# A change to a kernel

A Trainium2 kernel in raw Bass. Each change is traced through the code before it is run; then its result is given, and at the end why.

## The inputs

From the reference program:

~~~python
kernel_name = 'mk_gnn_preln_d1_gnn_r32_7c4d70'
_drawn_inputs = setup_inputs
def setup_inputs(seed: int=0):
    np.random.seed(seed)
    _w = jnp.asarray
    def _rec_inputs():
        import jax
        import jax.numpy as jnp
        _gk = jax.random.key(seed)
        x = -0.000202 + 1 * jax.random.normal(jax.random.fold_in(_gk, 1), (3125, 128), jnp.float32)
        _s = jax.random.randint(jax.random.fold_in(_gk, 2), (50000,), 0, 3125, jnp.int32)
        _d = jax.random.randint(jax.random.fold_in(_gk, 3), (50000,), 0, 3125, jnp.int32)
        _loop = jnp.arange(3125, dtype=jnp.int32)
        src = jnp.concatenate([_s, _d, _loop])
        dst = jnp.concatenate([_d, _s, _loop])
        _o = jnp.argsort(dst, stable=True)
        src = src[_o]
        dst = dst[_o]
        edge_attr_3 = -3.57403e-05 + 0.999761 * jax.random.normal(jax.random.fold_in(_gk, 12), (103125, 3), jnp.float32)
        return (x, src, dst, edge_attr_3)
    x, src, dst, edge_attr_3 = _rec_inputs()
    def _L0_gnn_setup():
        import jax, jax.numpy as jnp
        import numpy as np
        N_NODES = 50000
        N_EDGES = 50000
        IN_FEAT = 128
        INTER_DIM = 128
        OUT_FEAT = 128
        EDGE_DIM = 3
        LEAKY_SLOPE = 0.01
        key = jax.random.key(seed)
        k = jax.random.split(key, 7)
        h = jax.random.normal(k[0], (N_NODES, IN_FEAT), dtype=jnp.float32)
        edge_w = jax.random.normal(k[1], (N_EDGES, EDGE_DIM), dtype=jnp.float32)
        W1 = jax.random.normal(k[2], (INTER_DIM, IN_FEAT + EDGE_DIM), dtype=jnp.float32) * 0.1
        W2 = jax.random.normal(k[3], (OUT_FEAT, IN_FEAT + INTER_DIM), dtype=jnp.float32) * 0.1
        b2 = jax.random.normal(k[4], (OUT_FEAT,), dtype=jnp.float32) * 0.01
        src = jax.random.randint(k[5], (N_EDGES,), 0, N_NODES, dtype=jnp.int64) if jax.config.jax_enable_x64 else jax.random.randint(k[5], (N_EDGES,), 0, N_NODES, dtype=jnp.int32)
        dst = jax.random.randint(k[6], (N_EDGES,), 0, N_NODES, dtype=src.dtype)
        return {'h': h, 'edge_w': edge_w, 'W1': W1, 'W2': W2, 'b2': b2, 'src': src, 'dst': dst}
    _L0_gnn_all = _L0_gnn_setup()
    _L0_gnn_in = {k: v for k, v in _L0_gnn_all.items() if k in ('W1', 'W2', 'b2')}
    del _L0_gnn_all
    return {'x': x, 'src': src, 'dst': dst, 'edge_attr_3': edge_attr_3, 'L0_gnn_W1': _L0_gnn_in['W1'], 'L0_gnn_W2': _L0_gnn_in['W2'], 'L0_gnn_b2': _L0_gnn_in['b2']}
def setup_inputs(seed=0):
    import zlib
    import numpy as np
    out = dict(_drawn_inputs(seed))
    spreads = {}
    factors = {'edge_attr_3': 4.252, 'L0_gnn_b2': 8.0}
    for name, (base, spread) in spreads.items():
        noise = np.random.default_rng([zlib.crc32(name.encode()), seed]).standard_normal(out[name].shape)
        drawn = base * np.exp(spread * noise) if base else spread * noise
        out[name] = jnp.asarray(drawn.astype(out[name].dtype))
    for name, factor in factors.items():
        out[name] = (out[name] * factor).astype(out[name].dtype)
    return out
~~~

## The kernel

This version passes the check below. Lines that stand in the diff are not repeated here, as marked.

~~~python
import numpy as np
P = 128
NODES, EDGES, EDIM = 3125, 103125, 3
F = 128
SLOPE, EPS = 0.01, 1e-5
TPG = 8
GROUP = TPG * P
GROUPS = -(-EDGES // GROUP)
DMA_TILES = TPG - 1
LAST_STAGED = GROUPS + 1
KE = TPG * EDIM
TILES = -(-NODES // P)
FULL = NODES // P
REST = NODES - FULL * P
TPC = 5
CHUNKS = TILES // TPC
NPAD = TILES * P
WIN = 64
SHIFT = 6
assert NPAD >= NODES + 1 + WIN - 1
BANK = 512
SLOT_CREDIT = 2
def build(nc, x, src_cols, src_last, dst_cols, dst_rows, edge_rows, w1a, w1b, w2a, w2b, b2, proj, src_narrow, out):
    import concourse.bass as bass
    from concourse import mybir
    from contextlib import ExitStack
    fp32, bf16, i32, i16 = mybir.dt.float32, mybir.dt.bfloat16, mybir.dt.int32, mybir.dt.int16
    ALU, ACT, AX = mybir.AluOpType, mybir.ActivationFunctionType, mybir.AxisListType
    ds = bass.ds
    with ExitStack() as ctx:
        def sb(name, shape, dt=fp32):
            return ctx.enter_context(nc.sbuf_tensor(name, shape, dt))
        def sem(name):
            return ctx.enter_context(nc.semaphore(name))
        x_sb = sb("x_sb", [P, TILES, F])
        norm = sb("norm", [P, TILES, F])
        h_t = sb("h_t", [F, NPAD])
        p_sb = sb("p_sb", [P, TILES, F])
        u_sb = sb("u_sb", [P, TILES, F])
        stats = sb("stats", [P, TILES, 6])
        mv = sb("mv", [P, TILES, 2])
        std = sb("std", [P, TILES])
# ... lines 43 to 53 stand in the diff
        dst_f = sb("dst_f", [P, GROUPS * TPG])
        dst_g = sb("dst_g", [GROUPS, GROUP], i32)
        span = sb("span", [GROUPS, 2], i32)
        trips = sb("trips", [GROUPS, 2], i32)
        meta = sb("meta", [1, GROUPS, 2], i32)
        columns = sb("columns", [P, NPAD])
        idx = sb("idx", [P, 2, TPG], i32)
        ring = sb("ring", [P, 2, TPG, F])
        edge_t = sb("edge_t", [KE, 2, P])
        t_sb = sb("t_sb", [P, 2, TPG, F])
        t_rest = sb("t_rest", [P, 2, TPG, F])
        t_low = sb("t_low", [P, 2, TPG, F], bf16)
        hot = sb("hot", [P, 2, TPG, WIN], bf16)
        hot_x = sb("hot_x", [P, TPG, WIN], bf16)
        ones_b = sb("ones_b", [P, P], bf16)
        sums = sb("sums", [F, 2, NPAD])
        last_i = sb("last_i", [GROUPS, P], i32)
        last_n = sb("last_n", [GROUPS, P], i16)
        src_all = sb("src_all", [P, 2, P], i16)
        node_of = sb("node_of", [P, TILES, P], i16)
        hot_t = sb("hot_t", [P, 2, TILES, P], bf16)
# ... lines 75 to 82 stand in the diff
        flat = ps[:, :, :].rearrange("p b c -> p (b c)")
        edge_ps = flat[:, 0:DMA_TILES * F]
        last_ps = [ps[:, 2, 0:F], ps[:, 3, 0:F]]
        sum_ps = [flat[:, 4 * BANK:4 * BANK + 2 * WIN], flat[:, 5 * BANK:5 * BANK + 2 * WIN]]
        sum_x = flat[:, 4 * BANK + 2 * P:4 * BANK + 2 * P + 2 * WIN]
        low_ps = flat[:, 6 * BANK:8 * BANK]
# ... lines 89 to 103 stand in the diff
        parts0, rest1, parts1, parts2 = sem("parts0"), sem("rest1"), sem("parts1"), sem("parts2")
        staged = sem("staged")
        pool_tick = sem("pool_tick")
        gathered = [sem("gathered0"), sem("gathered1")]
        edge_in = [sem("edge_in0"), sem("edge_in1")]
        src_all_in = [sem("src_all_in0"), sem("src_all_in1")]
        edge_done, filled, picked, last_filled, hott_ready = (
            sem("edge_done"), sem("filled"), sem("picked"), sem("last_filled"), sem("hott_ready"))
        low_done, t_ready, rest_ready, parts_ready, hot_ready = (
            sem("low_done"), sem("t_ready"), sem("rest_ready"), sem("parts_ready"), sem("hot_ready"))
# ... lines 114 to 120 stand in the diff
        x_rows = x[0:FULL * P, :].rearrange("(t p) f -> p t f", p=P)
        @block.sync
        def _(sp):
            for c in range(CHUNKS):
                t1 = min((c + 1) * TPC, FULL)
# ... lines 126 to 140 stand in the diff
            def load_sources(g, s):
# ... lines 142 to 147 stand in the diff
                sp.wait_ge(hott_ready, g - 1)
                load_sources(g, s)
            with sp.Fori(1, (GROUPS - 1) // 2) as i:
                for s in range(2):
                    load_group(i * 2 + s, s)
            load_group(GROUPS - 1, 0)
            for c in range(CHUNKS):
                sp.wait_ge(fin_done, c + 1)
                t1 = min((c + 1) * TPC, FULL)
                sp.dma_start(out_rows[:, c * TPC:t1, :], res[:, c * TPC:t1, :]).then_inc(out_done, 16)
            sp.dma_start(out[FULL * P:NODES, :], res[0:REST, FULL, :]).then_inc(out_done, 16)
            sp.wait_ge(out_done, 16 * (CHUNKS + 1))
# ... lines 160 to 175 stand in the diff
            pool.wait_ge(proj_out, 16 * CHUNKS)
            def gather(g, s):
                pool.wait_ge(staged, g + 1)
                pool.sem_inc(pool_tick, 1)
                pool.wait_ge(filled, g + 1)
                pool.sem_inc(pool_tick, 1)
                for t in range(DMA_TILES):
                    nc.gpsimd.indirect_dma_start(
                        ring[:, s, t, :], None, proj,
                        bass.IndirectOffsetOnAxis(ap=idx[:, s, t:t + 1], axis=0),
                        compute_op=ALU.add).then_inc(gathered[s], 16)
            gather(0, 0)
            gather(1, 1)
            with pool.Fori(1, (GROUPS - 1) // 2) as i:
                for s in range(2):
                    gather(i * 2 + s, s)
# ... lines 192 to 220 stand in the diff
                               edge_ps).then_inc(filled, 1)
            def fill_last(g, s):
                act.wait_ge(picked, g + 1)
                nc.scalar.copy(ring[:, s, DMA_TILES, :], last_ps[s]).then_inc(last_filled, 1)
            def low(g, s, uses):
                act.wait_ge(last_filled, g + 1)
                act.wait_ge(gathered[s], uses * 16 * DMA_TILES)
                if not (isinstance(g, int) and g == 0):
                    act.wait_ge(t_ready, g)
                nc.scalar.mul(low_ps, ring[:, s].rearrange("p t f -> p (t f)"), SLOPE).then_inc(low_done, 1)
            def refill(g, s):
                act.wait_ge(t_ready, g - 1)
                fill(g, s)
# ... lines 234 to 252 stand in the diff
                low(i * 2 + 2, 0, i + 2)
# ... lines 254 to 259 stand in the diff
                tiles = slice(c * TPC, (c + 1) * TPC)
                dve.wait_ge(std_done, c + 1)
                nc.vector.reciprocal(rstd[:, tiles], std[:, tiles]).then_inc(rstd_done, 1)
                dve.wait_ge(rstd_done, c + 1)
                for t in range(c * TPC, (c + 1) * TPC):
                    nc.vector.tensor_scalar(norm[:, t, :], x_sb[:, t, :], mv[:, t, 0:1], rstd[:, t:t + 1],
                                            ALU.subtract, ALU.mult).then_inc(norm_done, 1)
            for c in range(CHUNKS):
                dve.wait_ge(x_in[c], 32 if c == CHUNKS - 1 else 16)
                for t in range(c * TPC, (c + 1) * TPC):
                    nc.vector.bn_stats(stats[:, t, :], x_sb[:, t, :]).then_inc(stats_done, 1)
                dve.wait_ge(stats_done, (c + 1) * TPC)
                for t in range(c * TPC, (c + 1) * TPC):
                    last = nc.vector.bn_aggr(mv[:, t, :], stats[:, t, :])
# ... lines 274 to 280 stand in the diff
            dve.wait_ge(span_done, 2)
            nc.vector.tensor_tensor(span[:, 0:1], span[:, 1:2], trips[:, 0:1], ALU.subtract).then_inc(dif_done, 1)
            dve.wait_ge(dif_done, 1)
# ... lines 284 to 294 stand in the diff
                    columns[:, ds(at, WIN)].unsqueeze(1).to_broadcast([P, TPG, WIN]), ALU.is_equal)
# ... lines 296 to 328 stand in the diff
                msgs, low = ring[:, s].rearrange("p t f -> p (t f)"), low_ps
                whole, rest, least = (a[:, s].rearrange("p t f -> p (t f)") for a in (t_sb, t_rest, t_low))
                dve.wait_ge(sums_ready, g + SLOT_CREDIT - 1)
                dve.wait_ge(low_done, g + 1)
                nc.vector.tensor_tensor(whole, msgs, low, ALU.max).then_inc(t_ready, 1)
                if restage:
                    stage(g + 2, s)
                dve.wait_ge(t_ready, g + 1)
                nc.vector.tensor_tensor(rest, whole, upper(whole), ALU.subtract).then_inc(rest_ready, 1)
                dve.wait_ge(rest_ready, g + 1)
                nc.vector.tensor_tensor(least, rest, upper(rest), ALU.subtract).then_inc(parts_ready, 1)
                if not first:
                    dve.wait_ge(sums_ready, g + SLOT_CREDIT)
                    dve.wait_ge(summed, g + SLOT_CREDIT - 1)
                    accumulate(sum_ps[1 - s], dve.snap(prev_reg, min_val=0, max_val=NODES)).then_inc(summed, 1)
                with dve.If(more > 0):
                    dve.reg_mov(at_reg, base)
                    with dve.Fori(0, more):
                        dve.reg_add(at_reg, at_reg, WIN)
                        at = dve.snap(at_reg, min_val=0, max_val=NODES)
                        dve.reg_add(extra_reg, extra_reg, 1)
                        extras = dve.snap(extra_reg)
                        one_hot(hot_x[:, :, :], g, at).then_inc(xhot_ready, 1)
                        dve.wait_ge(summed, g + SLOT_CREDIT)
                        dve.wait_ge(xsums_ready, extras)
                        accumulate(sum_x, at).then_inc(xsummed, 1)
                        dve.wait_ge(xsummed, extras)
                dve.reg_mov(prev_reg, base)
                if not last:
                    following = dve.value_load(meta[0:1, ds(g + 1, 1), 0], min_val=0, max_val=NODES)
                    if first:
                        one_hot(hot[:, 1 - s], g + 1, following).then_inc(hot_ready, 1)
                    else:
                        dve.wait_ge(sums_ready, g + SLOT_CREDIT)
                        one_hot(hot[:, 1 - s], g + 1, following).then_inc(hot_ready, 1)
                    dve.reg_mov(base_reg, following)
                if sources:
                    dve.wait_ge(picked, g + 2)
                    one_hot_sources(g + 3, 1 - s, uses)
            group(0, 0, 2, first=True)
            with dve.Fori(0, (GROUPS - 5) // 2) as i:
                group(i * 2 + 1, 1, i + 3)
                group(i * 2 + 2, 0, i + 3)
            group(GROUPS - 4, 1, (GROUPS + 1) // 2)
            group(GROUPS - 3, 0, 0, sources=False)
            group(GROUPS - 2, 1, 0, restage=False, sources=False)
            group(GROUPS - 1, 0, 0, restage=False, sources=False, last=True)
            dve.wait_ge(sums_ready, GROUPS + SLOT_CREDIT)
            dve.wait_ge(summed, GROUPS - 1 + SLOT_CREDIT)
            accumulate(sum_ps[(GROUPS - 1) % 2], dve.snap(base_reg, min_val=0, max_val=NODES)).then_inc(summed, 1)
            dve.wait_ge(degree_ps, 1)
# ... lines 380 to 401 stand in the diff
                    t = c * TPC + j
# ... lines 403 to 417 stand in the diff
                for lo, hi in ((0, BANK), (BANK, DMA_TILES * F)):
                    last = nc.tensor.matmul(edge_ps[:, lo:hi], edge_t[:, s, :], diag[:, lo:hi], start=True, stop=True)
                last.then_inc(edge_done, 1)
            def pick(s):
                for c in range(TILES):
                    for part in range(3):
# ... lines 424 to 448 stand in the diff
                for t in range(TPG):
                    parts = (upper(t_sb[:, s, t, :]), upper(t_rest[:, s, t, :]), t_low[:, s, t, :])
                    for n, part in enumerate(parts):
                        nc.tensor.matmul(dst[:, 0:WIN], part, one_hots[:, t, :],
                                         start=(t == 0 and n == 0), stop=(t == TPG - 1 and n == 2))
                for t in range(TPG):
                    last = nc.tensor.matmul(dst[:, WIN:2 * WIN], ones_b[:, :], one_hots[:, t, :],
                                            start=(t == 0), stop=(t == TPG - 1))
                return last
            extra_reg = pe.alloc_register("pe_extra_reg")
            pe.reg_mov(extra_reg, 0)
            def group(g, s):
                more = pe.value_load(meta[0:1, ds(g, 1), 1], min_val=0, max_val=NODES >> SHIFT)
                pe.wait_ge(summed, g + SLOT_CREDIT - 1)
                pe.wait_ge(hot_ready, g + 1)
                pe.wait_ge(parts_ready, g + 1)
                products(sum_ps[s], s, hot[:, s]).then_inc(sums_ready, 1)
                with pe.If(more > 0):
                    with pe.Fori(0, more):
                        pe.reg_add(extra_reg, extra_reg, 1)
                        extras = pe.snap(extra_reg)
                        pe.wait_ge(xhot_ready, extras)
                        products(sum_x, s, hot_x[:, :, :]).then_inc(xsums_ready, 1)
            def next_rows(g, s, uses):
                pe.wait_ge(filled, g)
                pe.wait_ge(last_filled, g - 1)
                pe.wait_ge(edge_in[s], uses * 16)
# ... lines 476 to 492 stand in the diff
                    pe.wait_ge(fin_done, c - 2)
                for j in range(TPC):
                    t = c * TPC + j
                    last = nc.tensor.matmul(wide[c % 3][:, j * P:(j + 1) * P], sums[:, 0, t * P:(t + 1) * P], w2b_sb[:, :],
                                            start=True, stop=True)
                last.then_inc(fin_ps, 1)
def kernel(x, src, dst, edge_attr_3, L0_gnn_W1, L0_gnn_W2, L0_gnn_b2):
    import concourse.bacc as bacc
    from concourse import mybir
    from concourse.bass_utils import run_bass_kernel_spmd
    x, src, dst, edge = (np.asarray(a) for a in (x, src, dst, edge_attr_3))
    w1, w2, b2 = (np.asarray(a) for a in (L0_gnn_W1, L0_gnn_W2, L0_gnn_b2))
    src_pad = np.zeros((LAST_STAGED + 1) * GROUP, src.dtype)
    src_pad[:EDGES] = src
    dst_pad = np.full(GROUPS * GROUP, NODES, dst.dtype)
    dst_pad[:EDGES] = dst
    edge_pad = np.zeros((GROUPS * GROUP, EDIM), edge.dtype)
    edge_pad[:EDGES] = edge
    arrays = {
        "x": x,
        "src_cols": np.ascontiguousarray(src_pad.reshape(-1, P).T),
        "src_last": np.ascontiguousarray(src_pad[:GROUPS * GROUP].reshape(GROUPS, TPG, P)[:, TPG - 1]),
        "dst_cols": np.ascontiguousarray(dst_pad.reshape(-1, P).T),
        "dst_rows": dst_pad.reshape(GROUPS, GROUP),
        "edge_rows": np.ascontiguousarray(edge_pad.reshape(GROUPS, TPG, P, EDIM).transpose(0, 1, 3, 2).reshape(GROUPS, KE, P)),
        "w1a": np.ascontiguousarray(w1[:, :F].T),
        "w1b": np.ascontiguousarray(w1[:, F:].T),
        "w2a": np.ascontiguousarray(w2[:, :F].T),
        "w2b": np.ascontiguousarray(w2[:, F:].T),
        "b2": b2.reshape(1, F),
    }
    nc = bacc.Bacc("TRN2", target_bir_lowering=False, num_devices=1)
    args = [nc.dram_tensor(k, a.shape, mybir.dt.from_np(a.dtype), kind="ExternalInput").ap() for k, a in arrays.items()]
    proj = nc.dram_tensor("proj", (NPAD, F), mybir.dt.float32, kind="Internal").ap()
    src_narrow = nc.dram_tensor("src_narrow", (GROUPS, P), mybir.dt.int16, kind="Internal").ap()
    out = nc.dram_tensor("out", (NODES, F), mybir.dt.float32, kind="ExternalOutput").ap()
    build(nc, *args, proj, src_narrow, out)
    result = run_bass_kernel_spmd(nc, [arrays], core_ids=[0])
    return result.results[0]["out"]
~~~

## The check

Each version is built for the chip and then run in the instruction-level simulator with its race detector on. The run must end, and the outputs must be finite and agree with the reference within bounds. A version can fail by a data race, a semaphore race, a deadlock, NaN or inf, wrong values, a read of memory that it has not written, or a refusal by the build. The simulator fills memory that was never written with NaN and refuses most reads of bytes that still belong to an earlier tile. The race detector takes semaphore waits and drains, with what follows from them, as order. Queue order serves between TensorE's matmuls and transposes, except in the row-tile case below; on another engine it does not order a compute instruction's write after an earlier compute instruction's read, whatever the distance. It also counts as data races, when nothing orders them, two engines on one PSUM bank and 32-partition quadrant, reads included; two matmuls from different row tiles of one tiling mode into one bank and quadrant; and two Pool instructions in which different Q7 cores both read or both write the same 16 partitions, the cores being counted from each operand's start partition. A wait on an engine's compute instruction covers its earlier compute instructions. Most reads of SBUF or PSUM bytes last written under another tensor's name are refused, padding included.

## Change 1, to the kernel above

~~~diff
--- before.py
+++ after.py
@@ -43,11 +43,10 @@
         rstd = sb("rstd", [P, TILES])
         eps = sb("eps", [P, 1])
         ident = sb("ident", [P, P])
-        ones = sb("ones", [P, P])
         w1a_sb = sb("w1a_sb", [F, F])
         w2a_sb = sb("w2a_sb", [F, F])
         w2b_sb = sb("w2b_sb", [F, F])
-        b2_sb = sb("b2_sb", [1, F])
+        b2_all = sb("b2_all", [P, F])
         w1b_diag = sb("w1b_diag", [KE, TPG, F])
         src_sb = sb("src_sb", [P, (LAST_STAGED + 1) * TPG], i32)
         dst_i = sb("dst_i", [P, GROUPS * TPG], i32)
@@ -75,8 +74,8 @@
         p_parts = sb("p_parts", [P, TILES, 3, F], bf16)
         degree = sb("degree", [P, TILES])
         inv_degree = sb("inv_degree", [P, TILES])
+        p_rest = norm
         res = norm
-        p_rest = norm
         def upper(a):
             return a.bitcast(bf16).rearrange("p (f h) -> p f h", h=2)[:, :, 1]
         ps = ctx.enter_context(nc.psum_tensor("ps", [P, 8, BANK], fp32))
@@ -89,15 +88,15 @@
         wide = [flat[:, 2 * b * BANK:2 * b * BANK + TPC * P] for b in range(4)]
         x_in = [sem(f"x_in{c}") for c in range(CHUNKS)]
         rest_zero = sem("rest_zero")
-        consts = sem("consts")
+        early, consts = sem("early"), sem("consts")
         diag_zero = sem("diag_zero")
-        w_in = sem("w_in")
+        w1_in, w2_in, b2_in = sem("w1_in"), sem("w2_in"), sem("b2_in")
         diag_in = sem("diag_in")
         src_in, dst_in, dstg_in = sem("src_in"), sem("dst_in"), sem("dstg_in")
         stats_done, mv_done, std_done, rstd_done = sem("stats_done"), sem("mv_done"), sem("std_done"), sem("rstd_done")
         norm_done, turned, h_done = sem("norm_done"), sem("turned"), sem("h_done")
         proj_ps, proj_sb, proj_out = sem("proj_ps"), sem("proj_sb"), sem("proj_out")
-        u_ps, u_done = sem("u_ps"), sem("u_done")
+        u_ps, u_done, u_biased = sem("u_ps"), sem("u_done"), sem("u_biased")
         span_done, dif_done, trips_done, meta_in, dstf_done = (
             sem("span_done"), sem("dif_done"), sem("trips_done"), sem("meta_in"), sem("dstf_done"))
         narrow_in, narrowed, narrow_out = sem("narrow_in"), sem("narrowed"), sem("narrow_out")
@@ -114,7 +113,9 @@
         sums_ready, summed = sem("sums_ready"), sem("summed")
         xhot_ready, xsums_ready, xsummed = sem("xhot_ready"), sem("xsums_ready"), sem("xsummed")
         degree_ps, degree_done, inv_done = sem("degree_ps"), sem("degree_done"), sem("inv_done")
-        fin_ps, fin_sum, fin_done, out_done = sem("fin_ps"), sem("fin_sum"), sem("fin_done"), sem("out_done")
+        fin_ps, fin_mean, fin_sum, fin_done, out_done = sem("fin_ps"), sem("fin_mean"), sem("fin_sum"), sem("fin_done"), sem("out_done")
+        U_STEPS = -(-TILES // 4)
+        U_FIRST = 4
         block = ctx.enter_context(nc.Block())
         proj_rows = proj.rearrange("(t p) f -> p t f", p=P)
         out_rows = out[0:FULL * P, :].rearrange("(t p) f -> p t f", p=P)
@@ -126,15 +127,15 @@
                 sp.dma_start(x_sb[:, c * TPC:t1, :], x_rows[:, c * TPC:t1, :]).then_inc(x_in[c], 16)
             sp.wait_ge(rest_zero, 1)
             sp.dma_start(x_sb[0:REST, FULL, :], x[FULL * P:NODES, :]).then_inc(x_in[CHUNKS - 1], 16)
+            sp.dma_start(last_i[:, :], src_last).then_inc(narrow_in, 16)
             sp.dma_start(src_sb[:, :], src_cols).then_inc(src_in, 16)
             for s in range(2):
                 sp.dma_start(edge_t[:, s, :], edge_rows[s]).then_inc(edge_in[s], 16)
-            sp.dma_start(last_i[:, :], src_last).then_inc(narrow_in, 16)
-            sp.wait_ge(trips_done, 2)
-            sp.dma_start(meta[:, :, :], trips[:, :]).then_inc(meta_in, 16)
-            for c in range(CHUNKS):
-                sp.wait_ge(proj_sb, c + 1)
-                sp.dma_start(proj_rows[:, c * TPC:(c + 1) * TPC, :], p_sb[:, c * TPC:(c + 1) * TPC, :]).then_inc(proj_out, 16)
+            sp.wait_ge(diag_zero, 1)
+            for t in range(TPG):
+                sp.dma_start(w1b_diag[t * EDIM:(t + 1) * EDIM, t, :], w1b).then_inc(diag_in, 16)
+            sp.dma_start(dst_g[:, :], dst_rows).then_inc(dstg_in, 16)
+            sp.dma_start(dst_i[:, :], dst_cols).then_inc(dst_in, 16)
             sp.wait_ge(narrowed, 1)
             sp.dma_start(src_narrow, last_n[:, :]).then_inc(narrow_out, 16)
             sp.wait_ge(narrow_out, 16)
@@ -142,6 +143,11 @@
                 sp.dma_start(src_all[:, s, :], src_narrow[ds(g, 1), :].to_broadcast([P, P])).then_inc(src_all_in[s], 16)
             load_sources(0, 0)
             load_sources(1, 1)
+            for c in range(CHUNKS):
+                sp.wait_ge(proj_sb, c + 1)
+                sp.dma_start(proj_rows[:, c * TPC:(c + 1) * TPC, :], p_sb[:, c * TPC:(c + 1) * TPC, :]).then_inc(proj_out, 16)
+            sp.wait_ge(trips_done, 2)
+            sp.dma_start(meta[:, :, :], trips[:, :]).then_inc(meta_in, 16)
             def load_group(g, s):
                 sp.wait_ge(edge_done, g - 1)
                 sp.dma_start(edge_t[:, s, :], edge_rows[ds(g, 1)].rearrange("a k e -> (a k) e")).then_inc(edge_in[s], 16)
@@ -160,16 +166,15 @@
         @block.gpsimd
         def _(pool):
             nc.gpsimd.memset(x_sb[:, FULL, :], 0.0).then_inc(rest_zero, 1)
-            nc.gpsimd.memset(eps[:, :], EPS).then_inc(consts, 1)
-            nc.gpsimd.memset(ident[:, :], 0.0).then_inc(consts, 1)
-            nc.gpsimd.memset(ones[:, :], 1.0).then_inc(consts, 1)
-            pool.wait_ge(consts, 3)
+            nc.gpsimd.memset(eps[:, :], EPS).then_inc(early, 1)
+            nc.gpsimd.memset(ident[:, :], 0.0).then_inc(early, 1)
+            pool.wait_ge(early, 2)
             nc.gpsimd.affine_select(out=ident[:, :], in_=ident[:, :], compare_op=ALU.not_equal, fill=1.0,
-                                    base=0, pattern=[[-1, P]], channel_multiplier=1).then_inc(consts, 1)
+                                    base=0, pattern=[[-1, P]], channel_multiplier=1).then_inc(early, 1)
             nc.gpsimd.memset(w1b_diag[:, :, :], 0.0).then_inc(diag_zero, 1)
+            nc.gpsimd.iota(node_of[:, :, :], pattern=[[P, TILES], [0, P]], base=0, channel_multiplier=1,
+                           allow_small_or_imprecise_dtypes=True).then_inc(consts, 1)
             nc.gpsimd.iota(columns[:, :], pattern=[[1, NPAD]], base=0, channel_multiplier=0,
-                           allow_small_or_imprecise_dtypes=True).then_inc(consts, 1)
-            nc.gpsimd.iota(node_of[:, :, :], pattern=[[P, TILES], [0, P]], base=0, channel_multiplier=1,
                            allow_small_or_imprecise_dtypes=True).then_inc(consts, 1)
             nc.gpsimd.memset(ones_b[:, :], 1.0).then_inc(consts, 1)
             nc.gpsimd.memset(sums[:, :, :], 0.0).then_inc(consts, 1)
@@ -192,29 +197,36 @@
             gather(GROUPS - 1, 0)
         @block.scalar
         def _(act):
-            def evacuate(c):
-                act.wait_ge(turned, c + 1)
-                nc.scalar.activation(h_t[:, c * TPC * P:(c + 1) * TPC * P], wide[c % 2], ACT.Relu).then_inc(h_done, 1)
-                act.wait_ge(proj_ps, c + 1)
-                nc.scalar.copy(p_sb[:, c * TPC:(c + 1) * TPC, :].rearrange("p t f -> p (t f)"), wide[2 + c % 2]).then_inc(proj_sb, 1)
-            for dst, source in ((w1a_sb, w1a), (w2a_sb, w2a), (w2b_sb, w2b)):
-                act.dma_start(dst[:, :], source).then_inc(w_in, 16)
-            act.dma_start(b2_sb[:, :], b2).then_inc(w_in, 16)
-            act.dma_start(dst_g[:, :], dst_rows).then_inc(dstg_in, 16)
-            act.dma_start(dst_i[:, :], dst_cols).then_inc(dst_in, 16)
-            act.wait_ge(diag_zero, 1)
-            for t in range(TPG):
-                act.dma_start(w1b_diag[t * EDIM:(t + 1) * EDIM, t, :], w1b).then_inc(diag_in, 16)
-            act.wait_ge(consts, 8)
-            for c in range(CHUNKS):
+            def inverse_std(c):
                 tiles = slice(c * TPC, (c + 1) * TPC)
                 act.wait_ge(mv_done, c + 1)
                 nc.scalar.activation(std[:, tiles], mv[:, tiles, 1], ACT.Sqrt, bias=eps[:, 0:1]).then_inc(std_done, 1)
+            act.dma_start(w1a_sb[:, :], w1a).then_inc(w1_in, 16)
+            act.wait_ge(early, 3)
+            inverse_std(0)
+            act.dma_start(w2a_sb[:, :], w2a).then_inc(w2_in, 16)
+            act.dma_start(w2b_sb[:, :], w2b).then_inc(w2_in, 16)
+            act.dma_start(b2_all[:, :], b2.to_broadcast([P, F])).then_inc(b2_in, 16)
+            inverse_std(1)
+            for c in range(CHUNKS + 1):
+                if c < CHUNKS:
+                    act.wait_ge(turned, c + 1)
+                    nc.scalar.activation(h_t[:, c * TPC * P:(c + 1) * TPC * P], wide[c % 2], ACT.Relu).then_inc(h_done, 1)
+                    if c + 2 < CHUNKS:
+                        inverse_std(c + 2)
+                    tiles = slice(c * TPC, (c + 1) * TPC)
+                    projected = wide[2 + c % 2].rearrange("p (t f) -> p t f", f=F)
+                    act.wait_ge(proj_ps, c + 1)
+                    nc.scalar.copy(p_sb[:, tiles, :], projected).then_inc(proj_sb, 1)
+                    nc.scalar.copy(p_parts[:, tiles, 0, :], projected).then_inc(parts0, 1)
                 if c >= 1:
-                    evacuate(c - 1)
-            evacuate(CHUNKS - 1)
-            def split_parts(which, source, done):
-                nc.scalar.copy(p_parts[:, :, which, :], source[:, :, :]).then_inc(done, 1)
+                    tiles = slice((c - 1) * TPC, c * TPC)
+                    act.wait_ge(rest1, c)
+                    nc.scalar.copy(p_parts[:, tiles, 1, :], p_rest[:, tiles, :]).then_inc(parts1, 1)
+            def keep_u(n):
+                k = min(4, TILES - 4 * n)
+                act.wait_ge(u_ps, n + 1)
+                nc.scalar.copy(u_sb[:, 4 * n:4 * n + k, :], ps[:, 6 + n % 2, 0:k * P].rearrange("p (t f) -> p t f", t=k)).then_inc(u_done, 1)
             def fill(g, s):
                 act.wait_ge(edge_done, g + 1)
                 nc.scalar.copy(ring[:, s, 0:DMA_TILES, :].rearrange("p t f -> p (t f)"),
@@ -234,19 +246,17 @@
                 fill_last(g, s)
             fill(0, 0)
             fill(1, 1)
-            act.wait_ge(proj_sb, CHUNKS)
-            split_parts(0, p_sb, parts0)
-            act.wait_ge(rest1, 1)
-            split_parts(1, p_rest, parts1)
-            for n in range(-(-TILES // 4)):
-                k = min(4, TILES - 4 * n)
-                act.wait_ge(u_ps, n + 1)
-                nc.scalar.copy(u_sb[:, 4 * n:4 * n + k, :], ps[:, 6 + n % 2, 0:k * P].rearrange("p (t f) -> p t f", t=k)).then_inc(u_done, 1)
+            for n in range(U_FIRST):
+                keep_u(n)
             fill_last(0, 0)
+            for n in range(U_FIRST, U_STEPS):
+                keep_u(n)
+            act.wait_ge(u_done, U_STEPS)
+            low(0, 0, 1)
+            act.wait_ge(t_ready, 1)
+            fill(2, 0)
             fill_last(1, 1)
-            act.wait_ge(u_done, -(-TILES // 4))
-            low(0, 0, 1)
-            refill(2, 0)
+            fill_last(2, 0)
             with act.Fori(0, (GROUPS - 3) // 2) as i:
                 low(i * 2 + 1, 1, i + 1)
                 refill(i * 2 + 3, 1)
@@ -254,6 +264,12 @@
                 refill(i * 2 + 4, 0)
             low(GROUPS - 2, 1, (GROUPS - 1) // 2)
             low(GROUPS - 1, 0, (GROUPS + 1) // 2)
+            act.wait_ge(inv_done, 1)
+            for c in range(CHUNKS):
+                act.wait_ge(fin_ps, c + 1)
+                for j in range(TPC):
+                    part = wide[c % 3][:, j * P:(j + 1) * P]
+                    nc.scalar.mul(part, part, inv_degree[:, c * TPC + j:c * TPC + j + 1]).then_inc(fin_mean, 1)
         @block.vector
         def _(dve):
             def normalize(c):
@@ -274,7 +290,33 @@
                 last.then_inc(mv_done, 1)
                 if c >= 1:
                     normalize(c - 1)
+                if c == 1:
+                    dve.wait_ge(narrow_in, 16)
+                    nc.vector.tensor_copy(last_n[:, :], last_i[:, :]).then_inc(narrowed, 1)
             normalize(CHUNKS - 1)
+            def stage(g, s):
+                nc.vector.tensor_copy(idx[:, s, :], src_sb[:, ds(g * TPG, TPG)]).then_inc(staged, 1)
+            dve.wait_ge(src_in, 16)
+            stage(0, 0)
+            stage(1, 1)
+            for c in range(CHUNKS + 1):
+                if c < CHUNKS:
+                    tiles = slice(c * TPC, (c + 1) * TPC)
+                    dve.wait_ge(turned, c + 1)
+                    dve.wait_ge(proj_sb, c + 1)
+                    dve.wait_ge(parts0, c + 1)
+                    nc.vector.tensor_tensor(p_rest[:, tiles, :], p_sb[:, tiles, :], p_parts[:, tiles, 0, :], ALU.subtract).then_inc(rest1, 1)
+                if c >= 1:
+                    tiles = slice((c - 1) * TPC, c * TPC)
+                    dve.wait_ge(parts1, c)
+                    nc.vector.tensor_tensor(p_parts[:, tiles, 2, :], p_rest[:, tiles, :], p_parts[:, tiles, 1, :], ALU.subtract).then_inc(parts2, 1)
+            def one_hot_sources(g, s, uses):
+                dve.wait_ge(src_all_in[s], uses * 16)
+                nc.vector.tensor_tensor(hot_t[:, s], src_all[:, s, :].unsqueeze(1).to_broadcast([P, TILES, P]),
+                                        node_of[:, :, :], ALU.is_equal).then_inc(hott_ready, 1)
+            dve.wait_ge(consts, 1)
+            for g in range(2):
+                one_hot_sources(g, g, 1)
             dve.wait_ge(dstg_in, 16)
             nc.vector.tensor_reduce(trips[:, 0:1], dst_g[:, :], AX.X, ALU.min).then_inc(span_done, 1)
             nc.vector.tensor_reduce(span[:, 1:2], dst_g[:, :], AX.X, ALU.max).then_inc(span_done, 1)
@@ -284,11 +326,6 @@
             nc.vector.tensor_scalar(trips[:, 1:2], span[:, 0:1], SHIFT, None, ALU.logical_shift_right).then_inc(trips_done, 2)
             dve.wait_ge(dst_in, 16)
             nc.vector.tensor_copy(dst_f[:, :], dst_i[:, :]).then_inc(dstf_done, 1)
-            dve.wait_ge(narrow_in, 16)
-            nc.vector.tensor_copy(last_n[:, :], last_i[:, :]).then_inc(narrowed, 1)
-            dve.wait_ge(src_in, 16)
-            def stage(g, s):
-                nc.vector.tensor_copy(idx[:, s, :], src_sb[:, ds(g * TPG, TPG)]).then_inc(staged, 1)
             def one_hot(dst, g, at):
                 return nc.vector.tensor_tensor(
                     dst, dst_f[:, ds(g * TPG, TPG)].unsqueeze(2).to_broadcast([P, TPG, WIN]),
@@ -296,33 +333,24 @@
             def accumulate(source, at):
                 part = sums[:, :, ds(at, WIN)]
                 return nc.vector.tensor_tensor(part, part, source.rearrange("p (a w) -> p a w", a=2), ALU.add)
-            def one_hot_sources(g, s, uses):
-                dve.wait_ge(src_all_in[s], uses * 16)
-                nc.vector.tensor_tensor(hot_t[:, s], src_all[:, s, :].unsqueeze(1).to_broadcast([P, TILES, P]),
-                                        node_of[:, :, :], ALU.is_equal).then_inc(hott_ready, 1)
             prev_reg = dve.alloc_register("prev_reg")
             base_reg = dve.alloc_register("base_reg")
             extra_reg = dve.alloc_register("extra_reg")
             at_reg = dve.alloc_register("at_reg")
-            stage(0, 0)
-            stage(1, 1)
-            dve.wait_ge(parts0, 1)
-            dve.wait_ge(turned, CHUNKS)
-            nc.vector.tensor_tensor(p_rest[:, :, :], p_sb[:, :, :], p_parts[:, :, 0, :], ALU.subtract).then_inc(rest1, 1)
-            dve.wait_ge(parts1, 1)
-            nc.vector.tensor_tensor(p_parts[:, :, 2, :], p_rest[:, :, :], p_parts[:, :, 1, :], ALU.subtract).then_inc(parts2, 1)
             dve.wait_ge(dstf_done, 1)
             dve.wait_ge(meta_in, 16)
-            dve.wait_ge(consts, 8)
+            dve.wait_ge(consts, 4)
             dve.sem_inc(summed, SLOT_CREDIT)
-            for g in range(2):
-                one_hot_sources(g, g, 1)
             first = dve.value_load(meta[0:1, 0:1, 0], min_val=0, max_val=NODES)
             one_hot(hot[:, 0], 0, first).then_inc(hot_ready, 1)
             dve.reg_mov(base_reg, first)
             dve.reg_mov(extra_reg, 0)
             dve.wait_ge(picked, 1)
             one_hot_sources(2, 0, 2)
+            dve.wait_ge(b2_in, 16)
+            dve.wait_ge(u_done, U_STEPS)
+            nc.vector.tensor_tensor(u_sb[:, :, :], u_sb[:, :, :], b2_all[:, :].unsqueeze(1).to_broadcast([P, TILES, F]),
+                                    ALU.add).then_inc(u_biased, 1)
             def group(g, s, uses, first=False, restage=True, sources=True, last=False):
                 base = dve.snap(base_reg, min_val=0, max_val=NODES)
                 more = dve.value_load(meta[0:1, ds(g, 1), 1], min_val=0, max_val=NODES >> SHIFT)
@@ -380,22 +408,18 @@
             nc.vector.tensor_scalar(degree[:, :], low_ps[:, 0:TILES], 1.0, None, ALU.max).then_inc(degree_done, 1)
             dve.wait_ge(degree_done, 1)
             nc.vector.reciprocal(inv_degree[:, :], degree[:, :]).then_inc(inv_done, 1)
-            dve.wait_ge(inv_done, 1)
+            dve.wait_ge(u_biased, 1)
             for c in range(CHUNKS):
                 tiles = slice(c * TPC, (c + 1) * TPC)
-                dve.wait_ge(fin_ps, c + 1)
-                for j in range(TPC):
-                    t = c * TPC + j
-                    part = wide[c % 3][:, j * P:(j + 1) * P]
-                    nc.vector.scalar_tensor_tensor(part, part, inv_degree[:, t:t + 1], u_sb[:, t, :], ALU.mult, ALU.add).then_inc(fin_sum, 1)
-                dve.wait_ge(fin_sum, (c + 1) * TPC)
-                nc.vector.scalar_tensor_tensor(res[:, tiles, :].rearrange("p t f -> p (t f)"), wide[c % 3], 0.0,
+                rows = wide[c % 3]
+                dve.wait_ge(fin_mean, (c + 1) * TPC)
+                nc.vector.tensor_tensor(rows, rows, u_sb[:, tiles, :].rearrange("p t f -> p (t f)"), ALU.add).then_inc(fin_sum, 1)
+                dve.wait_ge(fin_sum, c + 1)
+                nc.vector.scalar_tensor_tensor(res[:, tiles, :].rearrange("p t f -> p (t f)"), rows, 0.0,
                                                x_sb[:, tiles, :].rearrange("p t f -> p (t f)"), ALU.max, ALU.add).then_inc(fin_done, 1)
         @block.tensor
         def _(pe):
-            pe.wait_ge(consts, 8)
-            pe.wait_ge(w_in, 64)
-            for c in range(CHUNKS):
+            def turn(c):
                 if c >= 2:
                     pe.wait_ge(h_done, c - 1)
                 for j in range(TPC):
@@ -403,15 +427,21 @@
                     pe.wait_ge(norm_done, t + 1)
                     last = nc.tensor.transpose(wide[c % 2][:, j * P:(j + 1) * P], norm[:, t, :], ident[:, :])
                 last.then_inc(turned, 1)
+            pe.wait_ge(early, 3)
+            turn(0)
+            pe.wait_ge(w1_in, 16)
+            for c in range(CHUNKS):
+                if c + 1 < CHUNKS:
+                    turn(c + 1)
                 pe.wait_ge(h_done, c + 1)
                 if c >= 2:
                     pe.wait_ge(proj_sb, c - 1)
+                    pe.wait_ge(parts0, c - 1)
                 for j in range(TPC):
                     t = c * TPC + j
                     last = nc.tensor.matmul(wide[2 + c % 2][:, j * P:(j + 1) * P], h_t[:, t * P:(t + 1) * P], w1a_sb[:, :],
                                             start=True, stop=True)
                 last.then_inc(proj_ps, 1)
-            pe.wait_ge(proj_sb, CHUNKS)
             def edge_part(s):
                 diag = w1b_diag[:, :, :].rearrange("k t f -> k (t f)")
                 nc.tensor.matmul(last_ps[s], edge_t[:, s, :], diag[:, DMA_TILES * F:TPG * F], start=True, stop=False)
@@ -424,25 +454,35 @@
                         last = nc.tensor.matmul(last_ps[s], hot_t[:, s, c, :], p_parts[:, c, part, :],
                                                 start=False, stop=(c == TILES - 1 and part == 2))
                 last.then_inc(picked, 1)
-            pe.wait_ge(diag_in, 16 * TPG)
-            for s in range(2):
-                pe.wait_ge(edge_in[s], 16)
-                if s == 1:
-                    pe.wait_ge(filled, 1)
-                edge_part(s)
-            for n in range(-(-TILES // 4)):
+            def own_part(n):
                 if n >= 2:
                     pe.wait_ge(u_done, n - 1)
                 for j in range(min(4, TILES - 4 * n)):
                     t = 4 * n + j
-                    dst = ps[:, 6 + n % 2, j * P:(j + 1) * P]
-                    nc.tensor.matmul(dst, h_t[:, t * P:(t + 1) * P], w2a_sb[:, :], start=True, stop=False)
-                    last = nc.tensor.matmul(dst, ones[0:1, :], b2_sb[:, :], start=False, stop=True)
+                    last = nc.tensor.matmul(ps[:, 6 + n % 2, j * P:(j + 1) * P], h_t[:, t * P:(t + 1) * P], w2a_sb[:, :],
+                                            start=True, stop=True)
                 last.then_inc(u_ps, 1)
-            pe.wait_ge(parts2, 1)
-            for s in range(2):
-                pe.wait_ge(hott_ready, s + 1)
-                pick(s)
+            pe.wait_ge(diag_in, 16 * TPG)
+            pe.wait_ge(edge_in[0], 16)
+            edge_part(0)
+            pe.wait_ge(edge_in[1], 16)
+            pe.wait_ge(filled, 1)
+            edge_part(1)
+            pe.wait_ge(parts0, CHUNKS)
+            pe.wait_ge(w2_in, 32)
+            for n in range(U_FIRST):
+                own_part(n)
+            pe.wait_ge(parts2, CHUNKS)
+            pe.wait_ge(hott_ready, 1)
+            pick(0)
+            pe.wait_ge(filled, 2)
+            pe.wait_ge(last_filled, 1)
+            pe.wait_ge(edge_in[0], 32)
+            edge_part(0)
+            for n in range(U_FIRST, U_STEPS):
+                own_part(n)
+            pe.wait_ge(hott_ready, 2)
+            pick(1)
             pe.wait_ge(meta_in, 16)
             pe.sem_inc(sums_ready, SLOT_CREDIT)
             def products(dst, s, one_hots):
@@ -476,17 +516,19 @@
                 edge_part(s)
                 pe.wait_ge(hott_ready, g + 1)
                 pick(s)
+            pe.wait_ge(hott_ready, 3)
+            pick(0)
+            group(0, 0)
             with pe.Fori(0, (GROUPS - 3) // 2) as i:
-                for s in range(2):
-                    next_rows(i * 2 + s + 2, s, i + 2)
-                    group(i * 2 + s, s)
-            next_rows(GROUPS - 1, 0, (GROUPS + 1) // 2)
-            group(GROUPS - 3, 0)
+                next_rows(i * 2 + 3, 1, i + 2)
+                group(i * 2 + 1, 1)
+                next_rows(i * 2 + 4, 0, i + 3)
+                group(i * 2 + 2, 0)
             group(GROUPS - 2, 1)
             group(GROUPS - 1, 0)
             pe.wait_ge(summed, GROUPS + SLOT_CREDIT)
             for t in range(TILES):
-                last = nc.tensor.matmul(low_ps[:, t:t + 1], sums[0:1, 1, t * P:(t + 1) * P], ones[0:1, 0:1], start=True, stop=True)
+                last = nc.tensor.transpose(low_ps[:, t:t + 1], sums[0:1, 1, t * P:(t + 1) * P], ident[0:1, 0:1])
             last.then_inc(degree_ps, 1)
             for c in range(CHUNKS):
                 if c >= 3:
~~~

### Trace

1. The diff, in order.
 - Allocations: `ones` and `b2_sb` go, and `b2_all` [P, F] comes. `p_rest` and `res` still alias `norm`.
 - Semaphores: `consts` is split into `early` and `consts`, and `w_in` into `w1_in`, `w2_in`, `b2_in`. `u_biased`, `fin_mean`, `U_STEPS`, `U_FIRST` are new.
 - Sync queue: `last_i`, `w1b_diag`, `dst_g`, `dst_i` loads are moved, and the `proj` and `meta` DMAs come later.
 - Pool: memsets are reordered, and `node_of` comes before `columns`.
 - ACT: `inverse_std` is interleaved with ReLU, the projection copies and the `p_parts` parts 0 and 1, then come `keep_u` and the new fill order. A tail of `fin_mean` multiplies is added.
 - DVE: `narrowed` moves into the stats loop, and there is a per-chunk loop for `rest1`/`parts2`. `one_hot_sources` moves earlier, a bias add is made into `u_sb`, and the final sum is split.
 - PE: `turn` is pipelined one chunk ahead, `own_part` loses the bias matmul, and the `pick`/`group` order shifts. The degree is made by transpose.

2. Constants. EDGES = 103125, so GROUPS = 101. TILES = 25, FULL = 24, CHUNKS = 5, TPC = 5. `U_STEPS` = 7.

3. Pool counts. `early` gets eps, ident and affine_select, which makes 3. `affine_select` runs after `pool.wait_ge(early, 2)`. ACT and PE wait for 3, which covers `eps` and `ident`. `consts` gets `node_of`, `columns`, `ones_b` and `sums`, which makes 4. DVE's `wait_ge(consts, 1)` needs only `node_of`, whose increment is first on the Pool queue. The later `wait_ge(consts, 4)` covers `columns` and `sums`. These agree.

4. Weights. `w1_in` reaches 16 and PE waits 16 before the projection. `w2_in` reaches 32 from two DMAs and PE waits 32. `b2_all` is written by a broadcast DMA of a [1, F] source, 16 on `b2_in`, and DVE waits 16 before reading. `w1b_diag` is loaded after `sp.wait_ge(diag_zero, 1)`, and PE waits 128 on `diag_in`. Each has its writer before its reader.

5. Banks in the first phase. `wide[b]` covers 640 columns from bank 2b, so `wide[0]` is banks 0 and 1, and `wide[3]` is banks 6 and 7. `turn(2)` rewrites `wide[0]` after `h_done` 1, that is, after ACT read it. The projection for c=2 rewrites `wide[2]` after `proj_sb` 1 and `parts0` 1, covering both ACT reads. No overlap is left open there.

6. First-phase waits, c = 0. DVE: stats of chunk 0, `mv_done` 1. ACT: `inverse_std(0)`, `std_done` 1, then `inverse_std(1)` waits `mv_done` 2. DVE c=1: stats, `mv_done` 2, `normalize(0)` waits `std_done` 1, `norm_done` 5, then the narrow copy. ACT makes `std_done` 2. PE `turn(0)` gives `turned` 1. ACT's loop c=0: `turned` 1, ReLU, `h_done` 1, `inverse_std(2)` once `mv_done` is 3, `std_done` 3, then it waits `proj_ps` 1. PE at c=0 first does `turn(1)`, which needs `norm_done` 10, from `normalize(1)`, which DVE runs at its c=2 with `std_done` 2. Then `proj_ps` 1 follows. ACT copies `p_sb` and part 0: `proj_sb` 1, `parts0` 1. With c=0 there is no `rest1` wait.

7. ACT's loop at c = 1. `act.wait_ge(turned, 2)` is met, the ReLU raises `h_done` to 2, and `c + 2 < CHUNKS` is 3 < 5, so `inverse_std(3)` runs: it waits `mv_done` 4 and gives `std_done` 4. DVE reaches `mv_done` 4 at its c=3 and needs only earlier normalisations: `normalize(1)` at c=2, done. PE at c=1 does `turn(2)`, which needs `norm_done` 15 from `normalize(2)` with `std_done` 3, available. `proj_ps` becomes 2. ACT makes `proj_sb` 2 and `parts0` 2. Then, since c >= 1, it comes to `act.wait_ge(rest1, c)`, that is, `rest1` >= 1.

8. Question: can `rest1` reach 1 at that point? Its only increment is DVE's `nc.vector.tensor_tensor(p_rest[:, tiles, :], ...).then_inc(rest1, 1)`, in the new per-chunk loop; the old one is deleted. That loop stands after `for c in range(CHUNKS)` of the statistics, after `normalize(CHUNKS - 1)` and after `stage(0, 0)` and `stage(1, 1)`. So DVE must first pass `normalize(4)`.

9. `normalize(4)` begins with `dve.wait_ge(std_done, c + 1)`, that is, `std_done` >= 5. The increments on `std_done` are only in `inverse_std`, one each: calls 0 and 1 before ACT's loop, call 2 at c=0, call 3 at c=1, call 4 at c=2. By the time ACT stands at `rest1` >= 1, at the end of c=1, four calls have been made, so `std_done` is 4. Call 4 is in the next trip, behind the wait.

10. Could another engine supply either value? `std_done` is not touched by Pool, SP or PE in the printed lines, and the ACT and DVE blocks are fully seen between them and the diff. `mv_done` 5 is reached at DVE's c=4, but that does not help, as `inverse_std(4)` itself is behind the blocked ACT instruction. DVE's `normalize(3)` at c=4 needs `std_done` 4, which is there, so DVE proceeds to `normalize(4)` and stops. PE does `turn(3)` with `norm_done` 20 and `h_done` 2, then at c=2 waits `h_done` 3, which ACT's c=2 would give. All three engines stand: ACT on `rest1`, DVE on `std_done`, PE on `h_done`. The cycle is ACT to DVE to ACT. The waits are in program order on each queue, and the Trainium skill calls the ScalarE and VectorE queues strict FIFO, so no later instruction can slip past.

11. The others, briefly. SP waits `proj_sb` 3 for its third projection DMA and stops too. Pool waits `proj_out` 80 and stops.
 The degree transpose takes a [1, 128] input with `ident[0:1, 0:1]` into a [128, 1] fp32 PSUM column; shapes and dtypes match.
 The `fin_mean` multiplies write fp32 PSUM in place from ACT, a legal engine for PSUM, and DVE waits `(c + 1) * TPC`. These lie past the stall.

12. Races before the stall. The narrow copy reads `last_i` after `narrow_in` 16. SP's loads of `src_all` follow `narrow_out` 16. `p_rest` overwriting `norm` comes only after `turned`, and is never reached. The printed lines up to c=1 leave no unordered pair found here.

13. Weighing. The ACT–DVE cycle is independent of timing: `rest1` needs `std_done` 5, and `std_done` 5 needs the ACT instruction behind the `rest1` wait. It is met early, before the group loop. The forecast is that the run stalls in the opening phase, whatever the schedule.

Verdict before the run: it deadlocks (chance of passing: 2 in 100).

### Result

The version deadlocked.

~~~text
DeadlockException: Deadlock detected!
simulate(): machine quiescent with 25 timeline(s) still parked — deadlock:
  core 0 I-1314: parked on SemWait { wait: SyncWait { sync_type: semaphore, id: 122, ant_name: Some("h_done"), wait_mode: sem_ge_imm, wait_value: Some(3), wait_reg: None }, receive_overhead_ns: 12 }
  core 0 I-160: parked on SemWait { wait: SyncWait { sync_type: semaphore, id: 125, ant_name: Some("proj_out"), wait_mode: sem_ge_imm, wait_value: Some(80), wait_reg: None }, receive_overhead_ns: 8 }
  core 0 I-323: parked on SemWait { wait: SyncWait { sync_type: semaphore, id: 138, ant_name: Some("rest1"), wait_mode: sem_ge_imm, wait_value: Some(1), wait_reg: None }, receive_overhead_ns: 8 }
[cut]
~~~

## Trying a fix

Steps 8 to 10 found this fault: I-323 is parked on `rest1` 1 and I-1314 on `h_done` 3; the cut message does not print DVE's wait. ACT must issue `inverse_std(4)` before its first `rest1` wait. Delaying part 1 by one more chunk supplies that and keeps the interleaving.

~~~diff
--- before.py
+++ after.py
@@ -209,5 +209,5 @@
             act.dma_start(b2_all[:, :], b2.to_broadcast([P, F])).then_inc(b2_in, 16)
             inverse_std(1)
-            for c in range(CHUNKS + 1):
+            for c in range(CHUNKS + 2):
                 if c < CHUNKS:
                     act.wait_ge(turned, c + 1)
@@ -220,7 +220,7 @@
                     nc.scalar.copy(p_sb[:, tiles, :], projected).then_inc(proj_sb, 1)
                     nc.scalar.copy(p_parts[:, tiles, 0, :], projected).then_inc(parts0, 1)
-                if c >= 1:
-                    tiles = slice((c - 1) * TPC, c * TPC)
-                    act.wait_ge(rest1, c)
+                if c >= 2:
+                    tiles = slice((c - 2) * TPC, (c - 1) * TPC)
+                    act.wait_ge(rest1, c - 1)
                     nc.scalar.copy(p_parts[:, tiles, 1, :], p_rest[:, tiles, :]).then_inc(parts1, 1)
             def keep_u(n):
~~~

At c = 2 `inverse_std(4)` now precedes `rest1` >= 1, so `normalize(4)` can finish. Each later `rest1` value needs only a `parts1` value that an earlier ACT trip gives, and c = 6 copies the last chunk, so `parts2` can reach 5. The risk is a fault beyond the stall, in the new `pick` and `group` order, the degree transpose or the final sum. Their counts agree when traced, so a pass is likely. Chance of passing: 87 in 100.

The patched version passed the check.

The run confirms that the stall is gone and that all later phases pass, the degree transpose and `fin_mean` included, though the patched version was not run on a chip. It cures the fault. It moves each copy of part 1 one trip later; by the code a separate ACT loop after the chunk loop would also do, but that was not run. One correction: "needs only a `parts1` value" is false, since `rest1` also stands behind `dve.wait_ge(parts0, c + 1)` and two like waits.

## Why change 1 failed

An engine's waits run in its program order, and the queues of the code decide this case: a wait may not stand before work of its own engine that the awaited increment needs. Before the change ACT made all five standard deviations in its chunk loop and reached its one `rest1` wait after that loop. A chip would likely hang too, since the Trainium skill's hang page names an unsatisfiable set of semaphore waits as a usual cause; not run.

The trace in hindsight. The forecast was right. Steps 8 and 9 decided it. The printed message shows the stalls of ACT, PE and Pool that steps 10 and 11 give; those of DVE and SP follow from the code and are not among its printed lines. The recounts hold: 101 groups, 7 `U_STEPS`, `early` 3, `consts` 4. One slip, without effect on the forecast, is in step 1: the Pool memsets are not reordered; the memset of `ones` is dropped and the two `iota` calls change places. The claims past the stall in step 11, on the degree transpose and `fin_mean`, were not exercised by the failing run; the patched version leaves those lines untouched and passed.

To carry over. When a change interleaves two engines' per-chunk loops, compare each new wait's trip with the trip in which the same engine issues the work that the other engine must finish before the awaited increment.
